# A change to a kernel

A Trainium2 kernel in raw Bass. Each change is traced through the code before it is run; then its result is given, and at the end why.

## The kernel

This version passes the check below. Parts that the changes do not touch are left out, as marked.

~~~python
from contextlib import ExitStack
import numpy as np
import concourse.bass as bass
from concourse import mybir
F32 = mybir.dt.float32
F32R = mybir.dt.float32r
BF16 = mybir.dt.bfloat16
I8 = mybir.dt.int8
U32 = mybir.dt.uint32
ALU = mybir.AluOpType
ACT = mybir.ActivationFunctionType
AX_X = mybir.AxisListType.X
P = 128
SEQS, SEQ, DIM = 2, 512, 512
CHUNKS = SEQS * SEQ // P
# ... lines 16 to 24 left out
SSM_HEADS, HEAD_P, STATE, GROUPS, TAPS = 128, 64, 128, 8, 4
INNER = SSM_HEADS * HEAD_P
UNIT_HEADS = SSM_HEADS // GROUPS // 2
UNIT = UNIT_HEADS * HEAD_P
UT = UNIT // P
GROUP_W = INNER // GROUPS
STEPS = 2 * CHUNKS
# ... lines 32 to 39 left out
    def sb(self, name, shape, dt=F32, side=None):
        return self.ctx.enter_context(self.nc.sbuf_tensor(name, shape, dt, side=side))
# ... lines 42 to 45 left out
def wait(eng, sem, value):
    if not (isinstance(value, int) and value <= 0):
        eng.wait_ge(sem, value)
# ... lines 49 to 52 left out
def over(ap, n):
    p, a = ap.shape
    return ap.unsqueeze(2).to_broadcast([p, a, n])
# ... lines 56 to 60 left out
def attention(nc, d, keep):
    with ExitStack() as ctx:
# ... lines 63 to 105 left out
        k_done, exp_done, pv_done = n.sem("key_scores"), n.sem("exp_done"), n.sem("pv_done")
# ... lines 107 to 146 left out
        with nc.Block() as block:
            @block.sync
            def _(sp):
# ... lines 150 to 156 left out
                sp.dma_start(alphas[:].rearrange("p q o -> p (q o)"),
                             d["alphas"].to_broadcast([P, QUANT * DIM])).then_inc(in_q, 16)
# ... lines 159 to 162 left out
            def _(pe):
# ... lines 164 to 188 left out
                def for_maxima(b, par, u, it_next):
                    qc, heads = UNITS[u]
                    wide = (qc + 1) * P
                    for i, r in enumerate(heads):
                        if i == 2:
                            pe.wait_ge(rows_done, it_next + 1)
                        rows = slice(ROWS * (r % 2), ROWS * (r % 2) + ROWS)
# ... lines 196 to 202 left out
                def key_scores(it, par, r):
                    rows = slice(ROWS * (r % 2), ROWS * (r % 2) + ROWS)
                    if r % 2 == 0:
                        pe.wait_ge(*out_of(it, ("qm", r // 2)))
                    for u, unit in enumerate(k_units(r)):
                        wait(pe, exp_done, it * HEADS_K + r * 3 + u - 2)
# ... lines 209 to 214 left out
                def values(it, par, r):
                    pe.wait_ge(exp_done, it * HEADS_K + r * 3 + 3)
# ... lines 217 to 278 left out
            def _(act):
# ... lines 280 to 291 left out
                def body(it, par):
# ... lines 293 to 295 left out
                    def exps(r):
                        wait(act, pv_done, it * REP + r - 1)
                        for u, unit in enumerate(k_units(r)):
                            act.wait_ge(k_done, it * HEADS_K + r * 3 + u + 1)
                            wide = 2 * P if u == 2 else 4 * P
                            act.activation(probsT[:, r % 2, u * 512:u * 512 + wide], pK[:, u, 0:wide], ACT.Exp,
                                           scale=SCALE).then_inc(exp_done, 1)
# ... lines 303 to 311 left out
            def _(dve):
                dve.wait_ge(in_q, 32)
                done = 0
                for k in range(KT):
                    for q in range(QUANT):
# ... lines 317 to 319 left out
                        dve.tensor_tensor(dst, alphas[:, q], bases[:, k, q], ALU.mult).then_inc(weight, 1)
# ... lines 321 to 325 left out
                for k in range(KT):
                    dve.wait_ge(wo_high, k + 1)
                    dve.tensor_tensor(wo_parts[1][:, k], wo[:, k], wo_parts[0][:, k].bitcast(F32), ALU.subtract).then_inc(wo_low, 1)
# ... lines 329 to 342 left out
                def rows(it, par):
                    dve.wait_ge(*out_of(it, AHEAD[-1]))
                    high, low = qs[:, par, :, :, MAX_AT], qs[:, par, :, :, MAX_AT + 1]
                    dve.tensor_scalar(high, top[:], -1.0, None, ALU.mult).then_inc(max_high, 1)
                    dve.wait_ge(max_high, it + 2)
                    dve.scalar_tensor_tensor(low, top[:], -1.0, high.bitcast(F32), ALU.mult, ALU.subtract).then_inc(max_done, 1)
                def normalise(it):
# ... lines 350 to 357 left out
                    dve.tensor_tensor(dst.rearrange("p c (r e) -> p c r e", r=REP),
                                      o[:, :, 0:HD].rearrange("p (c r) e -> p c r e", r=REP),
                                      inv[:].rearrange("p (c r) -> p c r", r=REP).unsqueeze(3).to_broadcast([P, CPS, REP, HD]),
                                      ALU.mult).then_inc(norm_done, 1)
# ... lines 362 to 380 left out
            def _(pool):
# ... lines 382 to 397 left out
                def rotate(it, par):
# ... lines 399 to 405 left out
                    co = cos[:].unsqueeze(2).to_broadcast(shape)
                    si = sin[:].unsqueeze(2).to_broadcast(shape)
# ... lines 408 to 411 left out
                    for n_, (a, t) in enumerate(((even, co), (odd, si), (even, si), (odd, co))):
                        pool.tensor_tensor(prod[:, n_], a, t, ALU.mult).then_inc(rope, 1)
                    pool.wait_ge(rope, base + 4)
                    for at, (a, b, op) in enumerate(((0, 1, ALU.subtract), (2, 3, ALU.add))):
# ... lines 416 to 427 left out
                    pool.tensor_tensor(q_high, q_in.unsqueeze(2).to_broadcast([P, CPS * REP, 2, HD]),
                                       one[:].unsqueeze(1).to_broadcast([P, CPS * REP, 2, HD]), ALU.mult).then_inc(rope, 1)
                    pool.tensor_tensor(k_high, k_rot[:].unsqueeze(2).to_broadcast([P, CPS, 4, HD]),
                                       one[:, 0:1].unsqueeze(1).to_broadcast([P, CPS, 4, HD]), ALU.mult).then_inc(rope, 1)
# ... lines 432 to 434 left out
                    pool.tensor_tensor(q_low, q_in, q_high[:, :, 0].bitcast(F32), ALU.subtract).then_inc(rope, 1)
                    pool.tensor_tensor(k_low, k_rot[:].unsqueeze(2).to_broadcast([P, CPS, 2, HD]),
                                       k_high[:, :, 0:4:2].bitcast(F32), ALU.subtract).then_inc(rope, 1)
# ... lines 438 to 440 left out
                    pool.tensor_tensor(placed, src[:, :, (REP + 1) * HD:].unsqueeze(2).to_broadcast([P, CPS, REP, HD]),
                                       one[:, 0:1].unsqueeze(1).to_broadcast([P, CPS, REP, HD]), ALU.mult).then_inc(v_placed, 1)
                pool.wait_ge(in_tab, 32)
                bodies(pool, rotate)
class Plan:
    def __init__(self):
        self.first = [("x", j, 0) for j in range(UT)] + [("bc", 0, 0), ("bc", 0, 1), ("bc", 1, 0)]
        self.steps = []
        for k in range(STEPS):
            c, half = k % CHUNKS, k // CHUNKS
            ev = [] if half else [("cb", c)]
# ... lines 452 to 456 left out
        flat = [e for ev in self.steps for e in ev]
        self.fills = len(flat)
        self.convs = sum(e[0] != "cb" for e in flat)
    def events(self, g, k, last):
        fill = len(self.first) + self.fills * g + sum(len(e) for e in self.steps[:k])
        conv = len(self.first) + self.convs * g + sum(e[0] != "cb" for ev in self.steps[:k] for e in ev)
        out = []
        for e in self.steps[k]:
# ... lines 465 to 467 left out
            conv = conv + (e[0] != "cb")
        return out
    def emptied(self, g, k, i, sems):
        flat = [(kk, x) for kk, ev in enumerate(self.steps) for x in ev]
# ... lines 472 to 474 left out
        if p < 0:
            g, p = g - 1, p + len(flat)
        kk, event = flat[p]
        if event[0] == "cb":
            return sems["cb"], g * CHUNKS + event[1] + 1
# ... lines 480 to 483 left out
    def conv_parity(self, k, e):
        assert self.convs % 2 == 0
        at = [x for ev in self.steps[:k] for x in ev if x[0] != "cb"]
        return (len(self.first) + len(at) + [x for x in self.steps[k] if x[0] != "cb"].index(e)) % 2
    def ready(self, g, k, event):
# ... lines 489 to 491 left out
        if k < 0:
            count, k = count - self.convs, k + STEPS
        flat = [(kk, x) for kk, ev in enumerate(self.steps) for x in ev if x[0] != "cb"]
        return count + flat.index((k, event)) + 1
PLAN = Plan()
class Front:
    def __init__(self, nc, n):
# ... lines 499 to 507 left out
        self.cumB = n.sb("cum_all", [P, UNIT_HEADS, P])
        self.tab = n.sb("tables_in", [P, 3, CHUNKS, 2 * UNIT_HEADS])
        self.skip = n.sb("skip_in", [P, 2 * UNIT_HEADS])
# ... lines 511 to 522 left out
    def to_raw(self, sp, what, g, ahead, j):
        tile = slice(j * KT * P, (j + 1) * KT * P)
# ... lines 525 to 530 left out
    def group_tables(self, sp, tables, last, skips, g, ahead):
        first = (g + ahead) * 2 * UNIT_HEADS
        heads = slice(first, first + 2 * UNIT_HEADS) if isinstance(first, int) else bass.ds(first, 2 * UNIT_HEADS)
        for i in range(2):
            sp.dma_start(self.tab[:, i], tables[:, i, :, heads]).then_inc(self.in_tables, 16)
        sp.dma_start(self.tab[:, 2], last[:, :, heads].to_broadcast([P, CHUNKS, 2 * UNIT_HEADS])).then_inc(self.in_tables, 16)
        sp.dma_start(self.skip[:], indexed(skips, g, ahead).to_broadcast([P, 2 * UNIT_HEADS])).then_inc(self.in_tables, 16)
    def cums(self, sp, cum_rows, g, k, ahead=0):
        sp.dma_start(self.cumB[:].rearrange("p h t -> p (h t)"),
                     indexed(cum_rows[:, k // CHUNKS, k % CHUNKS], g, ahead).to_broadcast([P, UNIT_HEADS * P])
                     ).then_inc(self.in_cum, 16)
    def project(self, pe, event, bank, unit, group):
# ... lines 543 to 548 left out
        cols = slice(b * SEQ, (b + 1) * SEQ)
        split_product(pe, self.p_mix[:, bank], [lambda k, i=i: w[:, i, j, k] for i in range(2)],
                      [lambda k, x=x: x[:, k, cols] for x in (self.x_high, self.x_low)], KT).then_inc(self.mix_done, 1)
    def last_tap(self, act, event, fill, index, bank, par, half):
# ... lines 553 to 556 left out
        act.activation(self.conv[:, par], self.p_mix[:, bank], ACT.Identity, bias=w[:, TAPS:TAPS + 1],
                       scale=w[:, TAPS - 1:TAPS]).then_inc(self.tap_first, 1)
    def activate(self, act, event, index, par):
        kind, j, b = event
        cols = slice(b * SEQ, (b + 1) * SEQ)
# ... lines 562 to 564 left out
    def run_taps(self, dve, event, index, bank, par, half):
# ... lines 566 to 568 left out
        for back in range(1, TAPS):
            if back > 1:
                dve.wait_ge(self.taps, index * (TAPS - 1) + back - 1)
            m = dve.scalar_tensor_tensor(self.conv[:, par, back:], self.p_mix[:, bank, 0:SEQ - back],
                                         w[:, TAPS - 1 - back:TAPS - back], self.conv[:, par, back:],
                                         ALU.mult, ALU.add)
# ... lines 575 to 581 left out
    def x_low_part(self, pool, unit, j):
        pool.wait_ge(self.x_w_high, unit * UT + j + 1)
        pool.tensor_tensor(self.wx[:, 1, j], self.raw[:, j % 2], self.wx[:, 0, j].bitcast(F32),
                           ALU.subtract).then_inc(self.x_w_split, 1)
    def bc_low_part(self, pool, g, j):
        pool.wait_ge(self.bc_w_high, g * 2 + j + 1)
        pool.tensor_tensor(self.wbc[:, 1, j], self.raw[:, j], self.wbc[:, 0, j].bitcast(F32),
                           ALU.subtract).then_inc(self.bc_w_split, 1)
def layer0_tail(nc, d, keep):
    with ExitStack() as ctx:
# ... lines 592 to 627 left out
        def source(stage, c, k):
            if stage == 0:
                b, cc = divmod(c, CPS)
# ... lines 631 to 633 left out
        with nc.Block() as block:
            @block.sync
            def _(sp):
# ... lines 637 to 649 left out
                for u in range(2 * GROUPS):
                    sp.dma_start(keep["cum_dram"][u].rearrange("c h t -> h c t"),
                                 cum[u * UNIT_HEADS:(u + 1) * UNIT_HEADS, :].rearrange("h (c t) -> h c t", c=CHUNKS)
# ... lines 653 to 661 left out
            def _(pe):
# ... lines 663 to 696 left out
                for b in range(SEQS):
                    cols = slice(b * SEQ, (b + 1) * SEQ)
# ... lines 699 to 709 left out
            def _(act):
# ... lines 711 to 737 left out
                act.activation(dt[:], both, ACT.Identity, bias=head_small[:, 0:1]).then_inc(soft, 1)
# ... lines 739 to 741 left out
                act.activation(dabs[:], dabs[:], ACT.Exp, scale=-1.0).then_inc(soft, 1)
                act.wait_ge(soft, 3)
                act.activation(dabs[:], dabs[:], ACT.Ln, bias=1.0).then_inc(soft, 1)
                act.activation(head_small[:, 2:3], head_small[:, 1:2], ACT.Exp).then_inc(soft, 1)
# ... lines 746 to 755 left out
            def _(dve):
                dve.memset(neg_half[:], -0.5).then_inc(const2, 1)
                dve.memset(ones[:], 1.0).then_inc(const2, 1)
                def residual(i):
                    stage, c = divmod(i, CHUNKS)
# ... lines 761 to 770 left out
                def norm(i):
                    stage, c = divmod(i, CHUNKS)
                    dst = x0 if stage == 0 else acc
                    dve.wait_ge(rstd_done, i + 1)
                    dve.tensor_scalar(dst[:, c], dst[:, c], mv[:, i, 0:1], rstd[:, i:i + 1],
                                      ALU.subtract, ALU.mult).then_inc(norm_done, 1)
                def low_part(i):
# ... lines 778 to 784 left out
                    dve.tensor_tensor(low, pT[:, i % 2].rearrange("p (k t) -> p k t", k=KT), high.bitcast(F32),
                                      ALU.subtract).then_inc(flip_out, 1)
                low_part(0)
                for i in range(2 * CHUNKS):
# ... lines 789 to 798 left out
                    elif i == CHUNKS + 1:
                        dve.wait_ge(w_dt_high, 1)
                        dve.tensor_tensor(dt_low[:], w_dt[:], dt_high[:].bitcast(F32), ALU.subtract).then_inc(w_dt_low, 1)
# ... lines 802 to 808 left out
                    front.run_taps(dve, PLAN.first[i], i, i % 2, i % 2, 0)
                channel(0)
                channel(1)
                dve.wait_ge(soft, 5)
                dve.scalar_tensor_tensor(dt[:], dt[:], 0.0, dabs[:], ALU.max, ALU.add).then_inc(scan, 1)
                dve.wait_ge(scan, 1)
                dve.tensor_scalar(dabs[:], dt[:], head_small[:, 2:3], -1.0, ALU.mult, ALU.mult).then_inc(stats_done, 1)
                dve.wait_ge(stats_done, 4 * CHUNKS + 1)
                dve.wait_ge(const2, 2)
                for c in range(CHUNKS):
                    cols = slice(c * P, (c + 1) * P)
                    dve.tensor_tensor_scan(cum[:, cols], ones[:], dabs[:, cols], 0.0, ALU.mult, ALU.add).then_inc(scan, 1)
                for i in range(2, len(PLAN.first)):
                    channel(i)
            @block.gpsimd
            def _(pool):
                pool.wait_ge(const2, 2)
                for i in range(2 * CHUNKS):
                    if 2 <= i < 2 + KT:
                        k = i - 2
                        pool.wait_ge(w_lin_high, k + 1)
                        pool.tensor_tensor(w_parts[1][1][:, k], wq_t[:, k], w_parts[1][0][:, k].bitcast(F32),
                                           ALU.subtract).then_inc(w_lin_low, 1)
                    pool.wait_ge(var_done, i + 1)
                    pool.tensor_tensor(rstd[:, i:i + 1], ve[:, i:i + 1], neg_half[:], ALU.pow).then_inc(rstd_done, 1)
                    if 1 <= i <= UT:
                        front.x_low_part(pool, 0, i - 1)
                    elif UT < i <= UT + 2:
                        front.bc_low_part(pool, 0, i - 1 - UT)
def mixer(nc, d, keep):
    with ExitStack() as ctx:
        n = Named(nc, ctx)
        ident, acc, front = keep["ident"], keep["acc"], keep["front"]
        x_high, x_low, staged, small = front.x_high, front.x_low, front.staged, front.small
        X, BC, cumB, tab, skip, p_mix = front.X, front.BC, front.cumB, front.tab, front.skip, front.p_mix
        wg = n.sb("w_gate", [P, 2, KT, UNIT], F32R)
        wo = n.sb("w_out", [P, 2, UT, DIM], F32R)
        Btok = n.sb("b_tokens", [P, CHUNKS, STATE])
        cb = n.sb("cb", [P, CHUNKS, P])
        causal = n.sb("causal", [P, P])
        decay = keep["wq_t"][:].rearrange("p k n -> p (k n)").rearrange("p (a h t) -> p a h t", a=2, h=UNIT_HEADS)
        logs = n.sb("group_logs", [P, 3, CHUNKS, 2 * UNIT_HEADS])
        exps = n.sb("group_exps", [P, 3, CHUNKS, 2 * UNIT_HEADS])
        dtg = n.sb("group_dt", [P, CHUNKS, 2 * UNIT_HEADS])
        dtend = n.sb("group_dt_end", [P, CHUNKS, 2 * UNIT_HEADS])
        dg = n.sb("group_skip", [P, 2 * UNIT_HEADS])
        state = n.sb("state", [P, UNIT_HEADS, HEAD_P])
        xtok = n.sb("x_tokens", [P, UNIT_HEADS, HEAD_P])
        xs = n.sb("x_to_state", [P, UNIT_HEADS, HEAD_P])
        xdt = n.sb("x_dt", [P, UNIT_HEADS, HEAD_P])
        xskip = n.sb("x_skip", [P, UNIT_HEADS, HEAD_P])
        sg = n.sb("silu_gate", [P, UNIT])
        y = n.sb("y", [P, 2, UNIT])
        ssq = n.sb("sum_squares", [P, 2, CHUNKS])
        mean_sq = n.sb("mean_square", [P, CHUNKS, 2])
        rms = n.sb("inv_rms", [P, CHUNKS])
        neg_half = n.sb("neg_half3", [P, 1])
        yT = n.sb("yT", [P, 2, UT, P], F32R)
        half_out = keep["attn"][:].rearrange("p c g n -> p (c g n)").rearrange("p (c n) -> p c n", c=CHUNKS)
        p_gate = n.ps("p_gate", [P, 512])
        p_out, p_intra, p_inter = n.ps("p_out", [P, 512]), n.ps("p_intra", [P, 512]), n.ps("p_inter", [P, 512])
        p_state, p_flip = n.ps("p_state", [P, 512]), n.ps("p_flip", [P, 512])
        in_staged, in_cum, in_tables, in_small = front.in_staged, front.in_cum, front.in_tables, front.in_small
        mix_done, taps, conv_done = front.mix_done, front.taps, front.conv_done
        const3 = n.sem("const3")
        gate_high, gate_split = n.sem("gate_high"), n.sem("gate_split")
        out_high, out_split = n.sem("out_high"), n.sem("out_split")
        y_high = n.sem("y_high")
        logs_done, exps_done, group_done = n.sem("logs_steps"), n.sem("exps_done"), n.sem("group_ready")
        arg_done, exp_done, decay_done = n.sem("arg_done"), n.sem("decay_exp_done"), n.sem("decay_done")
        flip_done, flip_out = n.sem("flip_done"), n.sem("flip_emptied")
        xs_done, xdt_done, xskip_done = n.sem("xs_done"), n.sem("xdt_done"), n.sem("xskip_done")
        gate_done, sg_done = n.sem("gate_done"), n.sem("sg_done")
        cb_done = n.sem("cb_done")
        inter_done, carried_done = n.sem("inter_done"), n.sem("carried_done")
        st_done, state_steps, state_done = n.sem("st_done"), n.sem("state_steps"), n.sem("state_done")
        skip_sum = n.sem("skip_sum")
        intra_done, y_sum, y_done = n.sem("intra_done"), n.sem("y_sum"), n.sem("y_done")
        sq_done, ms_done, rms_done = n.sem("sq_done"), n.sem("ms_done"), n.sem("rms_done")
        out_done, out_free, both_done = n.sem("out_done"), n.sem("out_free"), n.sem("both_done")
        def carries(c):
            return c % CPS != 0
        def feeds(c):
            return c % CPS != CPS - 1
        PER_HALF = SEQS * (CPS - 1)
        def n_carries(g, k):
            return g * (2 * PER_HALF) + sum(carries(i % CHUNKS) for i in range(k))
        def n_feeds(g, k):
            return g * (2 * PER_HALF) + sum(feeds(i % CHUNKS) for i in range(k))
        def step(g, k):
            return g * STEPS + k
        def flip_index(g, k, back):
            s = step(g, k)
            if back:
                return 2 * s + (1 if isinstance(s, int) and s == GROUPS * STEPS - 1 else 2)
# ... lines 904 to 909 left out
        with nc.Block() as block:
            @block.sync
            def _(sp):
                def group(g, first, last):
                    for k in range(STEPS):
                        half, c = divmod(k, CHUNKS)
                        s = step(g, k)
                        if k + 1 < STEPS or not last:
                            sp.wait_ge(arg_done, s + 1)
                            front.cums(sp, keep["cum_rows"], g, (k + 1) % STEPS, (k + 1) // STEPS)
# ... lines 920 to 947 left out
            def _(pe):
                freed = {"taps": taps, "cb": cb_done}
                def flip_x(g, k):
                    cols = slice(k % CHUNKS * P, (k % CHUNKS + 1) * P)
# ... lines 952 to 955 left out
                def flip_y(g, k):
                    s = step(g, k)
# ... lines 958 to 962 left out
                def project_out(g, k):
                    s, half = step(g, k), k // CHUNKS
# ... lines 965 to 970 left out
                def group(g, first, last):
                    for k in range(STEPS):
                        half, c = divmod(k, CHUNKS)
                        s = step(g, k)
                        cols = slice(c * P, (c + 1) * P)
# ... lines 976 to 992 left out
                        if not (first and k == 0):
                            flip_y(g if k else g - 1, (k - 1) % STEPS)
                        if carries(c):
                            pe.wait_ge(state_done, n_feeds(g, k))
# ... lines 997 to 999 left out
                        for i, (e, fill, _) in enumerate(PLAN.events(g, k, last)):
                            if e[0] == "cb":
# ... lines 1002 to 1004 left out
                        if not (first and k == 0):
                            project_out(g if k else g - 1, (k - 1) % STEPS)
                        if feeds(c):
                            pe.wait_ge(xs_done, n_feeds(g, k) + 1)
                            if half == 0:
                                pe.wait_ge(cb_done, g * CHUNKS + c + 1)
                            wait(pe, state_done, n_feeds(g, k))
                            pe.matmul(p_state[:], Btok[:, c], xs[:].rearrange("p h e -> p (h e)"),
                                      start=True, stop=True).then_inc(st_done, 1)
                        if (k + 1) % CPS:
                            flip_x(g, k + 1)
                        pe.wait_ge(decay_done, s + 1)
                        pe.wait_ge(xdt_done, s + 1)
                        wait(pe, y_sum, s)
                        for h in range(UNIT_HEADS):
                            m = pe.matmul(p_intra[:, h * HEAD_P:(h + 1) * HEAD_P], decay[:, k % 2, h], xdt[:, h],
                                          start=True, stop=True)
                        m.then_inc(intra_done, 1)
                groups(pe, group)
                flip_y(GROUPS - 1, STEPS - 1)
                project_out(GROUPS - 1, STEPS - 1)
            @block.scalar
            def _(act):
                def gate_high_part(unit):
                    act.wait_ge(in_staged, unit * 32 + 16)
                    for k in range(KT):
                        act.activation(wg[:, 0, k], staged[:, k], ACT.Copy).then_inc(gate_high, 1)
                def out_high_part(unit, half):
                    act.wait_ge(in_staged, unit * 32 + 32)
                    for j in range(UT):
                        at_ = UT * (TAPS + 1) + j
                        act.activation(wo[:, 0, j], staged[:, j], ACT.Copy, scale=small[:, half, at_:at_ + 1]).then_inc(out_high, 1)
                gate_high_part(0)
                def empty_x(g, k):
                    act.wait_ge(flip_done, flip_index(g, k, False) + 1)
                    wait(act, xskip_done, step(g, k))
                    act.activation(xtok[:].rearrange("p h e -> p (h e)"), p_flip[:], ACT.Copy).then_inc(flip_out, 1)
                def empty_y(g, k):
                    s = step(g, k)
                    act.wait_ge(flip_done, flip_index(g, k, True) + 1)
                    wait(act, out_done, s)
                    act.activation(yT[:, 0].rearrange("p j t -> p (j t)"), p_flip[:], ACT.Copy).then_inc(y_high, 1)
                    act.activation(y[:, k % 2], y[:, k % 2], ACT.Square,
                                   accum_out=ssq[:, k // CHUNKS, k % CHUNKS:k % CHUNKS + 1]).then_inc(sq_done, 1)
                def keep_half(g, k):
                    act.wait_ge(out_done, step(g, k) + 1)
                    act.activation(half_out[:, k % CHUNKS], p_out[:], ACT.Copy).then_inc(out_free, 1)
                def group(g, first, last):
                    act.wait_ge(logs_done, g * 3 + 3)
                    wait(act, y_sum, step(g, 0))
                    act.activation(exps[:].rearrange("p a c h -> p (a c h)"), logs[:].rearrange("p a c h -> p (a c h)"),
                                   ACT.Exp).then_inc(exps_done, 1)
                    for k in range(STEPS):
                        half, c = divmod(k, CHUNKS)
                        s = step(g, k)
                        act.wait_ge(arg_done, s + 1)
                        flat = decay[:, k % 2].rearrange("p h t -> p (h t)")
                        act.activation(flat, flat, ACT.Exp).then_inc(exp_done, 1)
                        if c % CPS == 0:
                            empty_x(g, k)
                        act.wait_ge(gate_done, s + 1)
                        wait(act, y_done, s)
                        act.activation(sg[:], p_gate[:], ACT.Silu).then_inc(sg_done, 1)
                        before = (g if k else g - 1, (k - 1) % STEPS)
                        if not (first and k == 0):
                            empty_y(*before)
                        if c == CHUNKS - 1 and not (last and half):
                            gate_high_part(g * 2 + half + 1)
                        target = 1 - half if c >= CPS else half
                        convs = [(i, e) for i, e in enumerate(PLAN.events(g, k, last)) if e[0][0] != "cb"]
                        for i, (e, fill, index) in convs:
                            if e[0] == "x" and c == CPS:
                                act.wait_ge(in_small[target], (g + half) * 16 + 16)
                            if e == ("bc", 0, 0):
                                act.wait_ge(front.in_bc, g * 16 + 32)
                            front.last_tap(act, e, fill, index, PLAN.parity(k, i), PLAN.conv_parity(k, e), target)
                        for i, (e, fill, index) in convs:
                            front.activate(act, e, index, PLAN.conv_parity(k, e))
                        if not (first and k == 0) and before[1] < CHUNKS:
                            keep_half(*before)
                        if (k + 1) % CPS:
                            empty_x(g, k + 1)
                        if c == 0:
                            wait(act, out_done, s)
                            out_high_part(g * 2 + half, half)
                groups(act, group)
                empty_y(GROUPS - 1, STEPS - 1)
            @block.vector
            def _(dve):
                dve.memset(neg_half[:], -0.5).then_inc(const3, 1)
                def out_low_part(unit, half):
                    for j in range(UT):
                        at_ = UT * (TAPS + 1) + j
                        dve.wait_ge(out_high, unit * UT + j + 1)
                        m = dve.scalar_tensor_tensor(wo[:, 1, j], staged[:, j], small[:, half, at_:at_ + 1],
                                                     wo[:, 0, j].bitcast(F32), ALU.mult, ALU.subtract)
                    m.then_inc(out_split, 1)
                def decay_logs(g):
                    dve.wait_ge(in_tables, g * 64 + 64)
                    dve.tensor_copy(logs[:, 0], tab[:, 0]).then_inc(logs_done, 1)
                    dve.tensor_copy(logs[:, 2], tab[:, 2]).then_inc(logs_done, 1)
                    dve.tensor_tensor(logs[:, 1], tab[:, 2], tab[:, 0], ALU.subtract).then_inc(logs_done, 1)
                def arguments(s, k):
# ... lines 1108 to 1122 stand in the diff
                                      yT[:, 0].rearrange("p j t -> p (j t)").bitcast(F32), ALU.subtract).then_inc(flip_out, 1)
                def mean_square(g, k):
                    c = k % CHUNKS
                    at_ = g * CHUNKS + c
                    dve.wait_ge(sq_done, step(g, k) + 1)
                    dve.tensor_scalar(mean_sq[:, c, 0:1], ssq[:, 0, c:c + 1], ssq[:, 1, c:c + 1], 1.0 / GROUP_W,
                                      ALU.add, ALU.mult).then_inc(ms_done, 1)
                    dve.wait_ge(ms_done, at_ * 2 + 1)
                    dve.tensor_scalar(mean_sq[:, c, 1:2], mean_sq[:, c, 0:1], EPS, None, ALU.add).then_inc(ms_done, 1)
                def out_sum(g, k):
                    c = k % CHUNKS
                    at_ = g * CHUNKS + c
                    dve.wait_ge(out_done, step(g, k) + 1)
                    dve.wait_ge(rms_done, at_ + 1)
                    dve.scalar_tensor_tensor(acc[:, c], p_out[:], rms[:, c:c + 1], acc[:, c],
                                             ALU.mult, ALU.add).then_inc(out_free, 1)
                    dve.wait_ge(out_free, step(g, k) + 1)
# ... lines 1140 to 1146 stand in the diff
                    for k in range(STEPS):
                        half, c = divmod(k, CHUNKS)
                        s = step(g, k)
                        mine = slice(half * UNIT_HEADS, (half + 1) * UNIT_HEADS)
                        if k == STEPS - 1 and not last:
                            decay_logs(g + 1)
                            dve.wait_ge(logs_done, g * 3 + 6)
                        if k + 1 < STEPS or not last:
                            arguments(s + 1, (k + 1) % STEPS)
                        if k == 0:
                            dve.wait_ge(exps_done, g + 1)
                            dve.wait_ge(group_done, g * 3 + 1)
                            dve.tensor_tensor(dtend[:], dtg[:], exps[:, 1], ALU.mult).then_inc(group_done, 1)
                        events = PLAN.events(g, k, last)
                        if half == 0:
                            bank = PLAN.parity(k, 0)
                            dve.wait_ge(mix_done, events[0][1] + 1)
                            dve.tensor_copy(Btok[:, c], p_mix[:, bank, 0:P])
                            dve.tensor_tensor(cb[:, c], p_mix[:, bank, P:2 * P], causal[:], ALU.mult).then_inc(cb_done, 1)
# ... lines 1166 to 1171 stand in the diff
                            wait(dve, sq_done, s - 1)
                            carried = y[:, k % 2].rearrange("p (h e) -> p h e", h=UNIT_HEADS)
                            dve.tensor_tensor(carried, p_inter[:].rearrange("p (h e) -> p h e", h=UNIT_HEADS),
                                              over(exps[:, 0, c, mine], HEAD_P), ALU.mult).then_inc(carried_done, 1)
                            dve.wait_ge(carried_done, nc_ + 1)
                            dve.wait_ge(xskip_done, s + 1)
                            dve.tensor_tensor(xskip[:], xskip[:], carried, ALU.add).then_inc(skip_sum, 1)
                        else:
                            dve.wait_ge(xskip_done, s + 1)
                        if not (first and k == 0) and before[1] >= CHUNKS:
                            mean_square(*before)
                        for i, (e, fill, index) in enumerate(events):
                            if e[0] != "cb":
                                front.run_taps(dve, e, index, PLAN.parity(k, i), PLAN.conv_parity(k, e), 1 - half if c >= CPS else half)
                        if not (first and k == 0) and before[1] >= CHUNKS:
                            out_sum(*before)
                        if 3 <= c < 3 + UT and not (last and half):
                            front.x_high_part(dve, g * 5 + 4 + 3 * half + (c - 3) // 2, c - 3)
                        if k == CHUNKS and not last:
                            for j in range(2):
                                front.bc_high_part(dve, g * 5 + 6, j)
                        if feeds(c):
                            nf = n_feeds(g, k)
                            flat = state[:].rearrange("p h e -> p (h e)")
                            dve.wait_ge(st_done, nf + 1)
                            if carries(c):
                                dve.tensor_tensor(state[:], state[:], over(exps[:, 2, c, mine], HEAD_P),
                                                  ALU.mult).then_inc(state_steps, 1)
                                per = SEQS * (CPS - 2)
                                before_ = sum(feeds(i % CHUNKS) and carries(i % CHUNKS) for i in range(k))
                                dve.wait_ge(state_steps, g * (2 * per) + before_ + 1)
                                dve.tensor_tensor(flat, p_state[:], flat, ALU.add).then_inc(state_done, 1)
                            else:
                                dve.tensor_copy(flat, p_state[:]).then_inc(state_done, 1)
                        dve.wait_ge(intra_done, s + 1)
                        if carries(c):
                            dve.wait_ge(skip_sum, n_carries(g, k) + 1)
                        yk = y[:, k % 2]
                        wait(dve, sq_done, s - 1)
                        dve.tensor_tensor(yk, p_intra[:], xskip[:].rearrange("p h e -> p (h e)"),
                                          ALU.add).then_inc(y_sum, 1)
                        dve.wait_ge(sg_done, s + 1)
                        dve.wait_ge(y_sum, s + 1)
                        dve.tensor_tensor(yk, yk, sg[:], ALU.mult).then_inc(y_done, 1)
                        if c == 0:
                            out_low_part(g * 2 + half, half)
                groups(dve, group)
                y_low_part(GROUPS - 1, STEPS - 1)
                mean_square(GROUPS - 1, STEPS - 1)
                out_sum(GROUPS - 1, STEPS - 1)
            @block.gpsimd
            def _(pool):
                pool.memset(causal[:], 1.0).then_inc(const3, 1)
                pool.wait_ge(const3, 2)
                pool.affine_select(out=causal[:], in_=causal[:], compare_op=ALU.is_ge, fill=0.0, base=0,
                                   pattern=[[1, P]], channel_multiplier=-1).then_inc(const3, 1)
                def gate_low_part(unit):
                    for k in range(KT):
                        pool.wait_ge(gate_high, unit * KT + k + 1)
                        m = pool.tensor_tensor(wg[:, 1, k], staged[:, k], wg[:, 0, k].bitcast(F32), ALU.subtract)
                    m.then_inc(gate_split, 1)
                gate_low_part(0)
                def inverse_rms(g, k):
                    c = k % CHUNKS
                    pool.wait_ge(ms_done, (g * CHUNKS + c) * 2 + 2)
                    pool.tensor_tensor(rms[:, c:c + 1], mean_sq[:, c, 1:2], neg_half[:], ALU.pow).then_inc(rms_done, 1)
                def group(g, first, last):
                    for k in range(STEPS):
                        half, c = divmod(k, CHUNKS)
                        s = step(g, k)
                        mine = slice(half * UNIT_HEADS, (half + 1) * UNIT_HEADS)
                        if k == 0:
                            pool.wait_ge(group_done, g * 3 + 3)
                        pool.wait_ge(flip_out, flip_index(g, k, False) + 1)
                        if feeds(c):
                            wait(pool, st_done, n_feeds(g, k))
                            pool.tensor_tensor(xs[:], xtok[:], over(dtend[:, c, mine], HEAD_P),
                                               ALU.mult).then_inc(xs_done, 1)
                        wait(pool, intra_done, s)
                        pool.tensor_tensor(xdt[:], xtok[:], over(dtg[:, c, mine], HEAD_P),
                                           ALU.mult).then_inc(xdt_done, 1)
# ... lines 1253 to 1264 stand in the diff
                        if 3 <= c < 3 + UT and not (last and half):
                            front.x_low_part(pool, g * 2 + half + 1, c - 3)
                        if k == CHUNKS and not last:
                            for j in range(2):
                                front.bc_low_part(pool, g + 1, j)
                        if c == CHUNKS - 1 and not (last and half):
                            pool.wait_ge(gate_done, s + 1)
                            gate_low_part(g * 2 + half + 1)
                groups(pool, group)
                inverse_rms(GROUPS - 1, STEPS - 1)
def experts(nc, d, keep, out):
    with ExitStack() as ctx:
        n = Named(nc, ctx)
        ident, x3 = keep["ident"], keep["acc"]
        w = n.sb("w_experts", [P, KT, DIM + SIDE])
        w_high = n.sb("w_experts_high", [P, KT, DIM + SIDE], F32R)
        w_low = n.sb("w_experts_low", [P, KT, DIM + SIDE], F32R)
        wb = n.sb("w_lora_b", [P, 2, DIM])
        iota = n.sb("iota", [P, EXPERTS])
        neg_half = n.sb("neg_half4", [P, 1])
        stats = n.sb("ln4_stats", [P, 2, nc.vector.BN_STATS_DIM])
        mv = n.sb("ln4_mv", [P, 2 * CHUNKS, 2])
        ve = n.sb("ln4_ve", [P, 2 * CHUNKS])
        rstd = n.sb("ln4_rstd", [P, 2 * CHUNKS])
        xT = n.sb("x3T", [P, 2, 2, KT, P], F32R)
        side = n.sb("side", [P, 2, SIDE])
        top = n.sb("top8", [P, 2, 8])
        top_at = n.sb("top8_at", [P, 2, 8], U32)
        pick = n.sb("pick", [P, 2, 8])
        gates = n.sb("gates", [P, 2, 2, EXPERTS])
        h = n.sb("h", [P, 2, LORA])
        hT = n.sb("hT", [P, 2, 2, P])
        z = n.sb("z", [P, CHUNKS, DIM])
        pT = n.ps("pT4", [P, 2, 512])
        pB = n.ps("pB4", [P, 2, 512])
        pS = n.ps("pS4", [P, 2, 512])
        pH = n.ps("pH4", [P, 512])
        HALVES = ((0, P), (P, LORA))
        in_w4, in_b4, const4 = [n.sem(f"in_w4_{k}") for k in range(KT)], n.sem("in_b4"), n.sem("const4")
        w4_high, w4_low, w4_low_pool = n.sem("w4_high"), n.sem("w4_low"), n.sem("w4_low_pool")
# ... lines 1305 to 1312 left out
        with nc.Block() as block:
# ... lines 1314 to 1324 left out
            def _(pool):
# ... lines 1326 to 1329 left out
                for i in range(2 * CHUNKS):
                    pool.wait_ge(var_done, i + 1)
                    pool.tensor_tensor(rstd[:, i:i + 1], ve[:, i:i + 1], neg_half[:], ALU.pow).then_inc(rstd_done, 1)
                    if i in (3, 5):
                        k = 2 if i == 3 else 3
                        pool.wait_ge(w4_high, k + 1)
                        pool.tensor_tensor(w_low[:, k], w[:, k], w_high[:, k].bitcast(F32), ALU.subtract).then_inc(w4_low_pool, 1)
# ... lines 1337 to 1377 left out
            def _(act):
# ... lines 1379 to 1386 left out
                def exponential(c):
                    act.wait_ge(pick_steps, PICK * c + 4)
                    act.activation(pick[:, c % 2, 3:4], pick[:, c % 2, 2:3], ACT.Exp).then_inc(gap_exp, 1)
# ... lines 1390 to 1409 left out
            def _(dve):
# ... lines 1411 to 1416 left out
                def norm(i, dst, sem):
                    dve.wait_ge(rstd_done, i + 1)
                    dve.tensor_scalar(dst, dst, mv[:, i, 0:1], rstd[:, i:i + 1], ALU.subtract, ALU.mult).then_inc(sem, 1)
                def low(c):
                    dve.wait_ge(high4, c + 1)
                    dve.tensor_tensor(xT[:, c % 2, 1], pT[:, c % 2].rearrange("p (k t) -> p k t", k=KT),
                                      xT[:, c % 2, 0].bitcast(F32), ALU.subtract).then_inc(flip_out, 1)
                dve.wait_ge(const4, 2)
                for c in range(CHUNKS):
# ... lines 1426 to 1428 left out
                    if c in (4, 6):
                        k = 0 if c == 4 else 1
                        dve.wait_ge(w4_high, k + 1)
                        dve.tensor_tensor(w_low[:, k], w[:, k], w_high[:, k].bitcast(F32), ALU.subtract).then_inc(w4_low, 1)
# ... lines 1433 to 1435 left out
                def choose(c):
# ... lines 1437 to 1446 left out
                    then(dve.tensor_tensor(p[:, 2:3], top[:, par, 1:2], top[:, par, 0:1], ALU.subtract), 4)
# ... lines 1448 to 1452 left out
                    then(dve.tensor_tensor(p[:, 6:7], p[:, 5:6], p[:, 3:4], ALU.mult), 7)
                    dve.tensor_scalar(gates[:, par, 0], iota[:], p[:, 0:1], p[:, 5:6], ALU.is_equal, ALU.mult).then_inc(pick_steps, 1)
                    then(dve.tensor_scalar(gates[:, par, 1], iota[:], p[:, 1:2], p[:, 6:7], ALU.is_equal, ALU.mult), 9)
                    dve.scalar_tensor_tensor(gates[:, par, 0], gates[:, par, 0], 1.0, gates[:, par, 1],
                                             ALU.mult, ALU.add).then_inc(gate_sum, 1)
                    dve.wait_ge(gate_sum, c + 1)
                    wait(dve, hflip, c - 1)
                    dve.scalar_tensor_tensor(h[:, par].rearrange("p (e r) -> p e r", r=RANK),
                                             side[:, par, EXPERTS:].rearrange("p (e r) -> p e r", r=RANK), LORA_SCALE,
                                             over(gates[:, par, 0], RANK), ALU.mult, ALU.mult).then_inc(h_done, 1)
# ... lines 1463 to 1475 left out
def build(nc, d, out):
    cum_rows = nc.dram_tensor("cum_rows", [GROUPS, 2, CHUNKS, UNIT_HEADS * P], F32, kind="Internal").ap()
# ... lines 1478 to 1501 left out
def laid_out(x):
# ... lines 1503 to 1522 left out
    return {
# ... lines 1524 to 1536 left out
        "skip": f(np.asarray(x["L1_attn_D"]).reshape(GROUPS, 2 * UNIT_HEADS)),
# ... lines 1538 to 1552 left out
~~~

## The check

Each version is built for the chip and then run in the instruction-level simulator with its race detector on. The run must end, and the outputs must be finite and agree with the reference within bounds. A version can fail by a data race, a semaphore race, a deadlock, NaN or inf, wrong values, a read of memory that it has not written, or a refusal by the build. The simulator fills memory that was never written with NaN and refuses most reads of bytes that still belong to an earlier tile.

## Change 1, to the kernel above

~~~diff
--- before.py
+++ after.py
@@ -1108,15 +1108,20 @@
                     half, c = divmod(k, CHUNKS)
                     dve.wait_ge(in_cum, s * 16 + 16)
                     wait(dve, intra_done, s - 1)
-                    for h in range(UNIT_HEADS):
-                        head = half * UNIT_HEADS + h
-                        m = dve.tensor_scalar(decay[:, k % 2, h], cumB[:, h], logs[:, 0, c, head:head + 1], 0.0,
-                                              ALU.subtract, ALU.min)
-                    m.then_inc(arg_done, 1)
+                    mine = slice(half * UNIT_HEADS, (half + 1) * UNIT_HEADS)
+                    dve.tensor_tensor(decay[:, k % 2], cumB[:], over(logs[:, 0, c, mine], P), ALU.subtract).then_inc(arg_done, 1)
                 decay_logs(0)
                 dve.wait_ge(logs_done, 3)
                 arguments(0, 0)
                 dve.wait_ge(const3, 3)
+                def decay_product(g, k):
+                    half, c = divmod(k, CHUNKS)
+                    dve.wait_ge(exp_done, step(g, k) + 1)
+                    if half == 0:
+                        dve.wait_ge(cb_done, g * CHUNKS + c + 1)
+                    dve.scalar_tensor_tensor(decay[:, k % 2], decay[:, k % 2], 1.0,
+                                             cb[:, c].unsqueeze(1).to_broadcast([P, UNIT_HEADS, P]),
+                                             ALU.min, ALU.mult).then_inc(decay_done, 1)
                 def y_low_part(g, k):
                     dve.wait_ge(y_high, step(g, k) + 1)
                     dve.tensor_tensor(yT[:, 1].rearrange("p j t -> p (j t)"), p_flip[:],
@@ -1140,7 +1145,8 @@
                     dve.scalar_tensor_tensor(acc[:, c], half_out[:, c], rms[:, c:c + 1], acc[:, c],
                                              ALU.mult, ALU.add).then_inc(both_done, 1)
                 def group(g, first, last):
-                    wait(dve, decay_done, step(g, 0))
+                    wait(dve, xs_done, n_feeds(g, 0))
+                    wait(dve, xdt_done, step(g, 0))
                     wait(dve, xskip_done, step(g, 0))
                     dve.tensor_copy(dtg[:], tab[:, 1]).then_inc(group_done, 1)
                     dve.tensor_copy(dg[:], skip[:]).then_inc(group_done, 1)
@@ -1166,6 +1172,7 @@
                         before = (g if k else g - 1, (k - 1) % STEPS)
                         if not (first and k == 0):
                             y_low_part(*before)
+                        decay_product(g, k)
                         if carries(c):
                             nc_ = n_carries(g, k)
                             dve.wait_ge(inter_done, nc_ + 1)
@@ -1253,12 +1260,6 @@
                         wait(pool, y_sum, s)
                         pool.tensor_tensor(xskip[:], xtok[:], over(dg[:, mine], HEAD_P),
                                            ALU.mult).then_inc(xskip_done, 1)
-                        pool.wait_ge(exp_done, s + 1)
-                        if half == 0:
-                            pool.wait_ge(cb_done, g * CHUNKS + c + 1)
-                        pool.tensor_tensor(decay[:, k % 2], decay[:, k % 2],
-                                           cb[:, c].unsqueeze(1).to_broadcast([P, UNIT_HEADS, P]),
-                                           ALU.mult).then_inc(decay_done, 1)
                         before = (g if k else g - 1, (k - 1) % STEPS)
                         if not (first and k == 0) and before[1] >= CHUNKS:
                             inverse_rms(*before)
~~~

### Trace

1. The hunks in order.
 - `arguments`: eight `tensor_scalar` (subtract, min 0.0) become one `tensor_tensor` subtract over `decay[:, k % 2]`, `cumB` and `logs[:, 0, c, mine]`, incrementing `arg_done`.
 - New `decay_product` on Vector: waits `exp_done` and, in half 0, `cb_done`. It computes min 1.0 and then multiplies by `cb`, incrementing `decay_done`.
 - Group head: the wait on `decay_done` becomes waits on `xs_done` and `xdt_done`.
 - The call is placed after `y_low_part(*before)`.
 - Pool: the waits on `exp_done` and `cb_done` and the multiply are removed.

2. Shapes of `arguments`. UNIT_HEADS = 128/8/2 = 8. `decay[:, k % 2]` is [128, 8, 128] and `cumB` is [128, 8, 128]. For half 0 `mine` is 0:8 and for half 1 it is 8:16, the same heads as `half * UNIT_HEADS + h`. `over(..., P)` gives [128, 8, 128] with a zero last step. Both tensor inputs are whole-partition tensors in SBUF starting at partition 0, so the quadrant hazard of two SBUF inputs described by the Trainium skill ("VectorE: DVE Perf Modes") has no differing quadrants here. The operand form matches what `over` already feeds elsewhere.

3. Count of `arg_done`. Previously only the last of eight carried the increment, so it rose by one per step. It still rises by one. SP refills `cumB` after `arg_done >= s + 1`, and now the one reader is the instruction that increments. That is tighter than before.

4. Slot reuse of `decay`. `arguments(2, 2)` is issued at step 1 and waits `intra_done >= 1`, so the matmuls of step 0 on parity 0 are over. Those matmuls waited `decay_done >= 1`, so the new product of step 0 is over too. For step 9, issued at step 8, the wait is 8, covering step 7 on parity 1. For step 127 it is 126, covering step 125. The reuse is ordered.

5. Is the product ordered after Exp? ACT waits `arg_done >= s + 1`, exponentiates in place and increments `exp_done`; Vector waits `exp_done >= s + 1`. The product is in place with identical element order and one output per input element. PE then waits `decay_done >= s + 1`. Each cross-engine edge has a semaphore.

6. The same-engine read of `cb`. The Vector drain does not make a read-after-write safe without a semaphore, according to the Trainium skill ("VectorE: DVE Perf Modes"). At g = 0, k = 0 the writer raises `cb_done` to 1 and the product waits for 1. At k = 7 it waits 8. At k = 8 nothing writes `cb`, and all eight values were waited for on this same queue. In g = 1, k = 0 waits 9. The RAW is closed.

7. Overwriting `cb` in the next group. The read of `cb[:, 0]` at k = 8 of group 0 comes before the write at k = 0 of group 1 on one Vector queue. Between them stands `dve.wait_ge(intra_done, s + 1)` of step 8, which PE can only reach after `decay_done`. The old read closure through Pool is therefore unnecessary for `cb`.

8. What else did the removed `decay_done` wait cover at the group head? Pool reads `dtend` in `xs`, `dtg` in `xdt` and `dg` in `xskip`. SEQS is 2 and CPS is 4, so PER_HALF = 6 and a group has 12 feeding steps. At g = 1 the waits are `xs_done >= 12`, `xdt_done >= 16`, `xskip_done >= 16`. Pool increments `xs_done` only under `feeds(c)`, twelve times per group, so 12 is reachable and exact. At g = 7 they are 84, 112 and 112. All three buffers have their readers covered before `dtg`, `dg` and `dtend` are rewritten.

9. Pool without its two waits. `xs` still waits `st_done`, `xdt` waits `intra_done`, `xskip` waits `y_sum`. `x_low_part` and `bc_low_part` wait for their high parts, which Vector increments (the body of `x_high_part` is not printed). `gate_low_part` waits `gate_done` and `gate_high`. `inverse_rms` waits `ms_done`, which Vector increments after the previous group's `out_sum` read of `rms`. None of these read `decay` or `cb`. Whether an unprinted SP line waits on `decay_done` cannot be seen; its count per step is unchanged anyway.

10. `xtok` reuse. ACT `empty_x` waits `xskip_done`, not `decay_done`, and the removed multiply never read `xtok`. Nothing changes there.

11. Could the new place block? At step s Vector holds at `y_low_part(before)` for `y_high`. ACT issues Exp for step s before `empty_y(before)`, and its `arg_done >= s + 1` was raised at step s - 1 on Vector. So by the time `y_high` arrives, `exp_done` is already on its way. ACT reaches `empty_y` after `gate_done >= s + 1` and `y_done >= s`, the latter from the previous Vector step. PE waits `decay_done` only after `flip_y`, `project_out` and `flip_x`. For g = 0, k = 0, `arguments(0, 0)` precedes everything and Exp needs `exps` first, which needs `logs_done >= 3` only. No cycle appears. At k = 0 of group 1, ACT waits `y_sum >= 16`, raised at the end of step 15; that is also ahead of the product.

12. Legality of the product. `scalar_tensor_tensor` takes in0 `decay`, scalar 1.0, in1 the broadcast `cb` [128, 8, 128], with op0 min and op1 mult, all SBUF and partition 0. The same builder with max and add is used for `dt`. No PSUM operand is involved.

13. Values. For tokens where the argument is at most 0, exp is at most 1 and the min is idle, apart from a table rounding above 1. In the masked half the argument is positive; min(exp(a), 1) equals exp(min(a, 0)) = 1, and `cb` holds a causal 0 there. The product is 0 as before.

14. Overflow. The argument can reach the sum of up to 127 decay steps. If that sum passes about 88.7, Exp writes inf to `decay`. The inputs' size is not printed. min(inf, 1.0) = 1.0, and the clamp comes first, so inf times 0 is never formed. `decay` is read only by the product before PE gets it. The stated check demands finite outputs; whether an intermediate inf in an ACT result stops the run is not settled by anything printed.

15. Weighing. Ordering, counts and shapes close on the lines above. The riskiest new access is Vector's in-place product on `decay`, closed by `dve.wait_ge(exp_done, step(g, k) + 1)` and PE's `pe.wait_ge(decay_done, s + 1)`. The remaining doubt is a transient inf from the unclamped Exp, absorbed by `ALU.min` before the multiply. The forecast is that the version passes, with an objection to a transient inf as the main alternative.

Verdict before the run: it passes the check (chance of passing: 69 in 100).

### Result

The version produced NaN or inf.

~~~text
NonfiniteError: dt.float32@wq_t_set:[[2048, 128], [1, 1024]]_acted has 58765 nonfinite elements, 44.834136962890625%
~~~

## Trying a fix

Step 14 left open whether an infinite intermediate stops the run; it does. The view of `wq_t`, [[2048, 128], [1, 1024]], is `decay` at parity 0. Its 58765 nonfinite elements of 131072 are 44.83%, below the 65024 masked ones. The clamp must precede `ACT.Exp`.

~~~diff
--- before.py
+++ after.py
@@ -877,4 +877,5 @@
         logs_done, exps_done, group_done = n.sem("logs_steps"), n.sem("exps_done"), n.sem("group_ready")
         arg_done, exp_done, decay_done = n.sem("arg_done"), n.sem("decay_exp_done"), n.sem("decay_done")
+        arg_diff = n.sem("arg_diff")
         flip_done, flip_out = n.sem("flip_done"), n.sem("flip_emptied")
         xs_done, xdt_done, xskip_done = n.sem("xs_done"), n.sem("xdt_done"), n.sem("xskip_done")
@@ -1110,5 +1111,7 @@
                     wait(dve, intra_done, s - 1)
                     mine = slice(half * UNIT_HEADS, (half + 1) * UNIT_HEADS)
-                    dve.tensor_tensor(decay[:, k % 2], cumB[:], over(logs[:, 0, c, mine], P), ALU.subtract).then_inc(arg_done, 1)
+                    dve.tensor_tensor(decay[:, k % 2], cumB[:], over(logs[:, 0, c, mine], P), ALU.subtract).then_inc(arg_diff, 1)
+                    dve.wait_ge(arg_diff, s + 1)
+                    dve.tensor_scalar(decay[:, k % 2], decay[:, k % 2], 0.0, None, ALU.min).then_inc(arg_done, 1)
                 decay_logs(0)
                 dve.wait_ge(logs_done, 3)
~~~

The in-place `ALU.min` with 0.0 bounds every argument before `ACT.Exp`, so no element overflows. `arg_diff` rises once per step and orders the two Vector instructions; `arg_done` still rises once, after `cumB` has been read. The single wide subtraction and the product on Vector stay. New risks are one more semaphore and a race or wait in left-out lines that the early stop hid. The printed orderings close, so a pass is likely. Chance of passing: 86 in 100.

The patched version passed the check.

The run confirms that clamping before Exp ends the overflow, within the check's inputs; the patched version was not run on a chip. It cures the fault and keeps the product on Vector. It gives up the single-instruction form of `arguments`: two wide instructions with a wait on `arg_diff` between them replace the one. `ALU.min` with 1.0 in `decay_product` stays, now needed at most for a table rounding above 1.

## Why change 1 failed

The rule comes from the check's "NaN or inf", which the run applied to an activation's own output and not to final outputs alone. Before the change, `0.0` with `ALU.subtract, ALU.min` kept every argument at or below 0. `cum` scans `dabs`, minus a softplus times an exponential, so it falls with the token; the lines that carry it to `cumB` and `tab` are partly left out. Where the column token precedes the partition's, `cumB - logs` is positive.

On a chip (not run) the code would turn inf into 1.0 and then multiply by a causal 0, so likely only the checker objects. That rests on Vector's min taking inf and 1.0 to 1.0, which no run shown here tested.

The trace in hindsight. Step 14 found the place: "If that sum passes about 88.7, Exp writes inf to `decay`". It then left open whether an intermediate inf ends the run, and step 15 treated it as "absorbed by `ALU.min`". The check's list of failures names NaN or inf without confining it to the final outputs.

The size was not estimated either. The inputs are not printed, but `dt` is a softplus, about 0.69 at zero, and it is scaled by `head_small[:, 2:3]`, an exponential; over 127 steps that already reaches about 88 with a scale of 1. The removed clamp sat before the Exp and bounded the masked half, which made the overflow the leading risk.

Step 13 is right about the final product but tests only that, not the value between. The recounts in steps 4, 6 and 8 hold, and the patched version keeps the orderings they describe; its pass showed no second fault.

To carry over. When a clamp moves from before an Exp to after it, bound the unclamped argument over the masked entries as well. Where the checker inspects every activation output, an inf there fails even if the next instruction would remove it.
